# A change to a kernel

A Trainium2 kernel in raw Bass. Each change is traced through the code before it is run; then its result is given, and at the end why.

## The inputs

From the reference program:

~~~python
kernel_name = 'mk_decoder_preln_d1_seqx_r8_77fd4f'
~~~

The reference program's inputs, by name, type and shape:

~~~text
x: float32 [8, 128, 128]
ctx_1024: float32 [8, 128, 128]
mask_Bx1xSxS2_bk1: bool [8, 1, 128, 128]
L0_attn_Wq_w: float32 [128, 128]
L0_attn_Wq_b: float32 [128]
L0_attn_Wk_w: float32 [128, 128]
L0_attn_Wk_b: float32 [128]
L0_attn_Wv_w: float32 [128, 128]
L0_attn_Wv_b: float32 [128]
L0_attn_convq_w: float32 [128, 128, 3]
L0_attn_convq_b: float32 [128]
L0_attn_convk_w: float32 [128, 128, 3]
L0_attn_convk_b: float32 [128]
L0_attn_qproj_w: float32 [128, 256]
L0_attn_qproj_b: float32 [128]
L0_attn_kproj_w: float32 [128, 256]
L0_attn_kproj_b: float32 [128]
L0_attn_tau1_w: float32 [256, 1, 3]
L0_attn_tau1_b: float32 [256]
L0_attn_tau2_w: float32 [16, 256, 1]
L0_attn_tau2_b: float32 [16]
L0_attn_del1_w: float32 [256, 1, 3]
L0_attn_del1_b: float32 [256]
L0_attn_del2_w: float32 [16, 256, 1]
L0_attn_del2_b: float32 [16]
L0_attn_out_w: float32 [128, 128]
L0_attn_out_b: float32 [128]
L0_xattn_Wq: float32 [128, 128]
L0_xattn_bq: float32 [128]
L0_xattn_Wk: float32 [128, 128]
L0_xattn_bk: float32 [128]
L0_xattn_Wv: float32 [128, 128]
L0_xattn_bv: float32 [128]
L0_xattn_Wo: float32 [128, 128]
L0_xattn_bo: float32 [128]
L0_ffn_router_w: float32 [64, 128]
L0_ffn_e_bias: float32 [64]
L0_ffn_Wg: float32 [64, 128, 64]
L0_ffn_Wu: float32 [64, 128, 64]
L0_ffn_Wd: float32 [64, 64, 128]
L0_ffn_SWg: float32 [128, 128]
L0_ffn_SWu: float32 [128, 128]
L0_ffn_SWd: float32 [128, 128]
~~~

## The kernel

This version passes the check below. Parts that the changes do not touch are left out, as marked.

~~~python
from contextlib import ExitStack
import concourse.bass as bass
from concourse import mybir
F32 = mybir.dt.float32
F32R = mybir.dt.float32r
F16 = mybir.dt.float16
BF16 = mybir.dt.bfloat16
I32 = mybir.dt.int32
U8 = mybir.dt.uint8
ALU = mybir.AluOpType
ACT = mybir.ActivationFunctionType
AX = mybir.AxisListType
P = 128
B = 8
T = B * P
H, DK = 16, 8
G = 4
J = H // G
HALF = T // 2
E, I = 64, 64
PAIRS = E * I // P
GE = 8
# ... lines 23 to 25 left out
STEPS = 2 * B
# ... lines 27 to 31 left out
BODY = 8
# ... lines 33 to 36 left out
PACK_A = dict(ident=P, woT=P, ones_rows=1, wqT=P, wkT=P, wvT=P, cq=3 * P, ck=3 * P, qp1T=P, qp2T=P, kp1T=P, kp2T=P,
# ... lines 38 to 46 left out
def decoder_layer(nc, x, ctxT, mask, pack_a, pack_b, w3, outT):
    cols_a, n_a = columns(PACK_A)
    cols_b, n_b = columns(PACK_B)
    with ExitStack() as ctx:
        def sb(name, shape, dt=F32):
            return ctx.enter_context(nc.sbuf_tensor(name, shape, dt))
        def sem(name):
            return ctx.enter_context(nc.semaphore(name))
        bank = [ctx.enter_context(nc.psum_tensor(f"bank{i}", [P, 512], F32)) for i in range(8)]
        kept = 2 * P
        pa = sb("pa", [P, max(n_a, kept + E * I // 2)])
        pb = sb("pb", [P, n_b])
        A = lambda name: pa[:, cols_a[name][0]:cols_a[name][1]]
        Bw = lambda name: pb[:, cols_b[name][0]:cols_b[name][1]]
        ident = A("ident")
        ring = sb("ring", [P, RING, 3, P])
        xres = sb("xres", [P, B, P])
        xnT = sb("xnT", [P, B, P + 2])
# ... lines 65 to 68 left out
        xn = two[:, 1, :, :]
        masku = sb("masku", [P, B, P], U8)
# ... lines 71 to 76 stand in the diff
        foldq = sb("foldq", [P, 3, P])
        foldk = sb("foldk", [P, 3, P])
        foldb = sb("foldb", [P, 2])
        conv = sb("conv", [P, 4, B, P])
        probs = conv[:, :, :, :].rearrange("p a b t -> p (a b t)").rearrange("p (i j t) -> p i j t", i=8, j=J)
        tau2r = sb("tau2r", [P, 2, H, DK])
        edelta = sb("edelta", [P, B, H])
        qc = sb("qc", [P, B, P])
        kc = [qin[:, :, 1:1 + P], kin[:, :, 1:1 + P]]
        tauT = sb("tauT", [P, B, P])
        qhl = sb("qhl", [P, 2, B, P], F32R)
        khl = [sb(f"khl{n}", [P, 2, B, P], F32R) for n in range(2)]
        pick = sb("pick", [P, 4, G, P], F32R)
        qst = sb("qst", [P, G, B, P], F32R)
        kst = [sb(f"kst{n}", [P, G, B, P], F32R) for n in range(2)]
        kbd = sb("kbd", [P, 2, G, J, P], F32R)
        qbd = sb("qbd", [P, 2, G, J, P], F32R)
        vs = [sb(f"vs{n}", [P, B, H, DK + 1]) for n in range(2)]
# ... lines 95 to 100 left out
        xhl = khl[1][:, :, :, :].rearrange("p a b t -> p a (b t)")
        flat_tau, flat_q = (t[:, :, :].rearrange("p b t -> p (b t)") for t in (tauT, qc))
        flat_k = kin[:, :, :].rearrange("p b t -> p (b t)")
        HB, HE = B // 2, B // 2 * E
# ... lines 105 to 108 left out
        sfc = flat_k[:, 0:HE].rearrange("p (b g e) -> p b g e", b=HB, g=GE)
# ... lines 110 to 117 left out
        whigu, wlogu = (parts[:, 4 * i:4 * i + 4, :].rearrange("p (k m) c -> p k m c", k=2) for i in range(2))
        whid, wlod = (parts[:, 8 + 2 * i:10 + 2 * i, :] for i in range(2))
        sg = qin[:, :, 0:P]
        gu = conv[:, 0, :, :]
        hx = two[:, :, :, :].rearrange("p i (c b) t -> p (i c) b t", c=2)
        outs = qc[:, :, :].rearrange("p (c b) t -> p c (b t)", c=2)
        hhi = qbd[:, 0, :, :, :].rearrange("p g j t -> p g (j t)")
        hlo = qbd[:, 1, :, :, :].rearrange("p g j t -> p g (j t)")
        ld_x, ld_a, ld_b, ld_ctx, ld_mask = (sem(f"ld_{n}") for n in ("x", "a", "b", "ctx", "mask"))
# ... lines 127 to 132 stand in the diff
        bias_added = sem("bias_added")
        xT_done = sem("xT_done")
        xT_copied = sem("xT_copied")
# ... lines 136 to 140 left out
        v_copied = sem("v_copied")
        conv_part = sem("conv_part")
        conv_done = sem("conv_done")
        gelu_done = sem("gelu_done")
        tau_done = sem("tau_done")
        tau_ready = sem("tau_ready")
        delta_done = sem("delta_done")
        delta_sum = sem("delta_sum")
        delta_ready = sem("delta_ready")
        q_done = sem("q_done")
        q_ready = sem("q_ready")
# ... lines 152 to 155 left out
        khi_ready = sem("khi_ready")
        klo_ready = sem("klo_ready")
        qhi_ready = sem("qhi_ready")
        qlo_ready = sem("qlo_ready")
# ... lines 160 to 165 stand in the diff
        mask_ready = sem("mask_ready")
        const_ready = sem("const_ready")
        (scored, maxed, max_split, max_turned, qbd_high, qbd_ready, scoredT, exped, pv_done, o_copied, o_turned, normed,
# ... lines 169 to 176 left out
        xhi_ready = sem("xhi_ready")
        xlo_ready = sem("xlo_ready")
        x3T_ready = sem("x3T_ready")
        whigu_ready = sem("whigu_ready")
        wlogu_ready = sem("wlogu_ready")
# ... lines 182 to 184 left out
        ones_ready = sem("ones_ready")
        sel_ready = sem("sel_ready")
        bank4_zeroed = sem("bank4_zeroed")
        values_scaled = sem("values_scaled")
        coefb_done = sem("coefb_done")
        gate_done = sem("gate_done")
        up_done = sem("up_done")
        silu_done = sem("silu_done")
        gu_done = sem("gu_done")
        h_done = sem("h_done")
# ... lines 195 to 226 left out
        def add_bias(eng, bias, lo, hi, done):
            eng.wait_ge(xn_ready, done)
            eng.tensor_tensor(xres[:, lo:hi, :], xres[:, lo:hi, :],
                              bias.unsqueeze(1).broadcast_to([P, hi - lo, P]), ALU.add).then_inc(bias_added, 1)
# ... lines 231 to 236 stand in the diff
            for n in range(PEELED):
                body(0, n)
            with eng.Fori(0, TRIPS) as it:
                for k in range(PEELED, PEELED + BODY):
# ... lines 241 to 276 left out
        def _(pe):
            def half(t, c, shift=1):
                return t[:, 4 * c:4 * c + 4, shift:shift + P]
            def mm(out, lhsT, rhs, start=True, stop=True):
                return pe.matmul(out, lhsT, rhs, start=start, stop=stop)
# ... lines 282 to 286 left out
            def stack(out, m, hl, c, g, signal):
                mm(out[:, :], pick[:, m, g, :], hl[:, 0, 4 * c:4 * c + 4, :], True, False)
                mm(out[:, :], pick[:, m + 1, g, :], hl[:, 1, 4 * c:4 * c + 4, :], False, True).then_inc(signal, 1)
# ... lines 290 to 303 left out
            for c in range(2):
                mm(bank[7 - 7 * c][:, :], A("wkT"), half(xnT, c)).then_inc(in_done, 1)
            pe.wait_ge(fold_copied, 4)
            pe.wait_ge(in_copied, 2)
            for c in range(2):
# ... lines 309 to 314 stand in the diff
                    last = mm(bank[7 - 7 * c][:, :], foldk[:, k, :], half(kin, c, k), k == 0, k == 2)
# ... lines 316 to 368 stand in the diff
                if g == 0:
                    pe.wait_ge(kbd_ready[s % 2], 16 * J * (s // 2 + 1))
# ... lines 371 to 377 stand in the diff
                    pe.matmul(out[:, :].rearrange("p (g k) -> p g k", g=J), identb[:, :],
                              maskb[:, b, :].unsqueeze(1).broadcast_to([P, J, P]), start=True, stop=False)
                mm(out[:, :], qst[:, g, b, :], kbd[:, s % 2, g, :, :], n == 0, True).then_inc(scored, 1)
# ... lines 381 to 386 stand in the diff
                for g in range(G):
                    last = pe.matmul(bank[5][:, P * g:P * g + P], negmax[:, g, :], ident, start=False,
                                     stop=(g == G - 1), skip_group_check=True)
                last.then_inc(max_turned, 1)
# ... lines 391 to 411 left out
            def turn_out(s):
                pe.wait_ge(o_copied, s + 1)
                wait(pe, residual, s)
                for g in range(G):
                    last = pe.transpose(bank[6][:, P * g:P * g + P], oT[:, g, :], ident)
# ... lines 417 to 420 left out
                    .then_inc(on_turned, 1)
            def project(s):
# ... lines 423 to 453 stand in the diff
                    scores(s + 1, 0)
                if now:
# ... lines 456 to 465 stand in the diff
                    if early:
                        scores(s + 1, 2)
                    pv(s - 1, 2)
# ... lines 469 to 474 stand in the diff
                if early:
# ... lines 476 to 499 stand in the diff
                    turn_inputs(2, 0, bank[7])
                if s == STEPS - 1:
                    router_scores(0, bank[7])
                if s >= 1:
                    turn_on(s - 1)
            def accumulate_residual(b):
# ... lines 506 to 520 stand in the diff
                    last = pe.transpose(bank[7][:, :].bitcast(F16)[:, P * b:P * b + P],
                                        chl[:, b, :, :].rearrange("p a e -> p (a e)"), identh[:, :])
                last.then_inc(coefT_done, 1)
            def unit(it, k):
                n, pair = BODY * it + k, BODY // 2 * it + k // 2
                peeled = isinstance(it, int)
                c, w = k % 2, k // 2 % 2
                if not peeled or n < UNITS:
                    if peeled and n == 2:
                        pe.wait_ge(scores_ready, 2)
# ... lines 531 to 555 stand in the diff
                if not peeled or n >= LAG:
                    d, kd = BODY * it + (k - LAG), k - LAG
# ... lines 558 to 568 left out
        def _(act):
            def half(t, c, shift=0):
                return t[:, 4 * c:4 * c + 4, shift:shift + P]
            def four(b):
                return bank[b][:, :].rearrange("p (b t) -> p b t", b=4)
            def copy_inputs(n, c, b):
# ... lines 575 to 580 stand in the diff
                for r in range(2):
                    w0, b0 = cols_a[w][0] + 3 * r, cols_a[bias][0] + r
                    act.activation(conv[:, 2 * n + r, :, :], xnT[:, :, 0:P], ACT.Identity,
                                   bias=pa[:, b0:b0 + 1], scale=pa[:, w0:w0 + 1]).then_inc(conv_part, 1)
            def gelu(n):
                for r in range(2):
                    act.wait_ge(conv_done, 2 * n + r + 1)
                    act.activation(conv[:, 2 * n + r, :, :], conv[:, 2 * n + r, :, :], ACT.Gelu).then_inc(gelu_done, 1)
            def biased(dst, n, bias, banks):
                for c in range(2):
                    act.wait_ge(in_done, 2 * n + c + 1)
                    act.activation(half(dst, c, 1), four(banks[c]), ACT.Identity, bias=A(bias)).then_inc(in_copied, 1)
# ... lines 593 to 635 stand in the diff
                act.activation(oT[:, :, :].rearrange("p g t -> p (g t)"), bank[4][:, :], ACT.Copy)\
                    .then_inc(o_copied, 1)
# ... lines 638 to 660 left out
            def router_scores(c):
                act.wait_ge(logits_done, c + 1)
                act.activation(sc[:, 4 * c:4 * c + 4, :].rearrange("p b e -> p (b e)"), bank[7][:, 0:HE],
                               ACT.Sigmoid).then_inc(scores_ready, 1)
            def high_gate_up(pair, k):
                act.wait_ge(ld_w[k % RING], loaded(pair, k))
                act.activation(whigu[:, k % 2, :, :], ring[:, k % RING, 0:2, :], ACT.Copy).then_inc(whigu_ready, 1)
# ... lines 668 to 698 stand in the diff
                    expert_inputs(0, 7)
                if s == STEPS - 1:
# ... lines 701 to 707 left out
            def unit(it, k):
                n, pair, c = BODY * it + k, BODY // 2 * it + k // 2, k % 2
# ... lines 710 to 717 left out
                if isinstance(it, int) and n in (1, 2):
                    act.wait_ge(coefT_done, n)
                    tokens = slice(HALF * (n - 1), HALF * n)
                    act.activation(cT[:, tokens], bank[7][:, :].bitcast(F16)[:, tokens], ACT.Copy)\
# ... lines 722 to 728 stand in the diff
            over_units(act, unit, UNITS)
# ... lines 730 to 734 left out
        def _(dve):
            link, steps = chain(dve, dve_step)
            def stats_of(b):
                link(dve.bn_stats(stats[:, b, :], xres[:, b, :]))
                dve.bn_aggr(mv[:, b, :], stats[:, b, :]).then_inc(stats_ready, 1)
            def half(t, c, shift=0):
                return t[:, 4 * c:4 * c + 4, shift:shift + P]
            def four(b):
# ... lines 743 to 752 stand in the diff
            for n, (dst, proj) in enumerate(((foldq, "qp1T"), (foldk, "kp1T"))):
                dve.wait_ge(folded, n + 1)
                link(dve.tensor_copy(dst[:, :, :].rearrange("p k o -> p (k o)"), bank[2 + n][:, 0:3 * P]))
                dve.tensor_tensor(dst[:, 1, :], dst[:, 1, :], A(proj), ALU.add).then_inc(fold_copied, 1)
# ... lines 757 to 768 left out
            later_taps(0, "tau1")
            later_taps(1, "del1")
# ... lines 771 to 779 left out
            def values(n, bias, base):
                for c in range(2):
                    dve.wait_ge(v_done, base + c + 1)
                    for b in range(4 * c, 4 * c + 4):
                        last = dve.tensor_tensor(
                            vs[n][:, b, :, 0:DK],
                            bank[1 + c][:, P * (b % 4):P * (b % 4) + P].rearrange("p (h d) -> p h d", h=H),
                            bias.rearrange("p (h d) -> p h d", h=H), ALU.add)
                    last.then_inc(v_copied, 1)
            for c in range(2):
                dve.wait_ge(q_done, c + 1)
# ... lines 791 to 824 stand in the diff
                dve.tensor_reduce(rawmax[:, s % 2, g, :].unsqueeze(2), bank[i % 2][:, :].rearrange("p (j k) -> p j k", j=J),
# ... lines 826 to 833 left out
            def queries_with_max(s):
                dve.wait_ge(max_turned, s + 1)
                wait(dve, scoredT, G * (s - 1))
                for j in range(2, J):
                    r = slice(32 * j, 32 * j + 32)
                    last = dve.tensor_copy(qbd[r, s % 2, :, j, :], bank[5][r, :].rearrange("p (g t) -> p g t", g=G))
                last.then_inc(qbd_ready, 1)
            def norm(s):
# ... lines 842 to 844 left out
                wait(dve, on_turned, s)
                dve.tensor_tensor(on[:, :, :], o[:, :, 0:DK], rec[:, :].unsqueeze(2).broadcast_to([P, H, DK]),
                                  ALU.mult).then_inc(normed, 1)
# ... lines 848 to 855 stand in the diff
            def low_gate_up(pair, k):
                dve.wait_ge(whigu_ready, pair + 1)
                dve.tensor_tensor(wlogu[:, k % 2, :, :], ring[:, k % RING, 0:2, :], whigu[:, k % 2, :, :].bitcast(F32),
                                  ALU.subtract).then_inc(wlogu_ready, 1)
            def down_weights(pair, k):
                dve.wait_ge(ld_w[k % RING], loaded(pair, k))
                dve.tensor_copy(whid[:, k % 2, :], ring[:, k % RING, 2, :]).then_inc(whid_ready, 1)
# ... lines 863 to 878 stand in the diff
                taken[0] += n
                return flat_k[:, taken[0] - n:taken[0]]
            pairs = lambda w: scratch(NG * w).rearrange("p (n e) -> p n e", e=w)
# ... lines 882 to 888 stand in the diff
                                       Bw("e_bias").unsqueeze(1).broadcast_to([P, HB, E]), ALU.add))
                s8 = sfc[:, :, :, :].rearrange("p b g e -> p (b g) e")
                dve.tensor_tensor(a4, s8[:, :, 0:4], s8[:, :, 4:8], ALU.max).then_inc(dve_step, 1)
                steps[0] += 1
                link(dve.tensor_tensor(b4, s8[:, :, 0:4], s8[:, :, 4:8], ALU.min))
                hi, lo = a4, b4
                for width, (nh, t1, t2, nl) in rounds:
                    for out, half_of, op in ((nh, hi, ALU.max), (t1, hi, ALU.min), (t2, lo, ALU.max)):
                        dve.tensor_tensor(out, half_of[:, :, 0:width], half_of[:, :, width:2 * width], op)\
                            .then_inc(dve_step, 1)
                        steps[0] += 1
                    dve.wait_ge(dve_step, steps[0])
                    link(dve.tensor_tensor(nl, t1, t2, ALU.max))
# ... lines 902 to 907 stand in the diff
                dve.tensor_tensor(gcmp[:, 0, :, :, :], other, own, ALU.is_gt).then_inc(dve_step, 1)
                steps[0] += 1
                link(dve.tensor_tensor(gcmp[:, 1, :, :, :], other, own, ALU.is_equal))
                dve.wait_ge(ones_ready, 3 + GE)
                lowb = low[:, :, :].rearrange("p g f -> p (g f)").unsqueeze(1).broadcast_to([P, HB, GE * GE])
                f2 = lambda i: gcmp[:, i, :, :, :].rearrange("p b g f -> p b (g f)")
                link(dve.tensor_tensor(f2(2), f2(1), lowb, ALU.mult))
# ... lines 915 to 920 stand in the diff
                bs = slice(HB * c, HB * c + HB)
                for b in range(HB):
                    dve.max(top8[:, b, :], masked[:, b, :]).then_inc(dve_step, 1)
                steps[0] += HB
                dve.wait_ge(dve_step, steps[0])
                for b in range(HB):
                    dve.match_replace(replaced[:, b, :], top8[:, b, :], masked[:, b, :], -3e38).then_inc(dve_step, 1)
                steps[0] += HB
                dve.wait_ge(dve_step, steps[0])
                link(dve.tensor_tensor(coef[:, :, :], replaced[:, :, :], masked[:, :, :], ALU.not_equal))
                link(dve.tensor_tensor(coef[:, :, :], coef[:, :, :], sc[:, bs, :], ALU.mult))
                link(dve.tensor_reduce(wsum, coef[:, :, :], AX.X, ALU.add))
                link(dve.tensor_scalar(wsum, wsum, 1e-20, None, ALU.add))
                link(dve.reciprocal(wsum, wsum))
                link(dve.tensor_scalar(wsum, wsum, ROUTE_SCALE, None, ALU.mult))
                link(dve.tensor_tensor(coef[:, :, :], coef[:, :, :], wsum.unsqueeze(2).broadcast_to([P, HB, E]),
                                       ALU.mult))
                link(dve.tensor_copy(chl[:, bs, 0, :], coef[:, :, :]))
# ... lines 939 to 948 stand in the diff
                if s < STEPS:
                    split_max(s)
                if early:
                    maximum(s + 1, 0)
                if s < STEPS:
# ... lines 954 to 967 stand in the diff
                    maximum(s + 1, 2)
                    maximum(s + 1, 3)
                if s == STEPS - 1:
                    low_gate_up(0, 0)
# ... lines 972 to 980 stand in the diff
            choose_experts(1)
            def unit(it, k):
# ... lines 983 to 989 stand in the diff
                    wait(dve, down_done, n + (-3))
                    down_weights(pair, k // 2)
                dve.wait_ge(gu_done, n + 1)
# ... lines 993 to 998 left out
        def _(pool):
# ... lines 1000 to 1006 left out
            pool.memset(negmax[:, :, :], 0.0).then_inc(ones_ready, 1)
            pool.memset(qbd[:, :, :, :, :].bitcast(F32), 0.0).then_inc(rows_ready, 1)
            pool.memset(low[:, :, :], 0.0).then_inc(ones_ready, 1)
# ... lines 1010 to 1015 stand in the diff
                    pool.wait_ge(khi_ready, 2 * n + c + 1)
                    b4 = slice(4 * c, 4 * c + 4)
                    pool.tensor_tensor(khl[n][:, 1, b4, :], kc[n][:, b4, :], khl[n][:, 0, b4, :].bitcast(F32),
                                       ALU.subtract).then_inc(klo_ready, 1)
            pool.wait_ge(ld_mask, 16)
            pool.tensor_scalar(maskb[:, :, :], masku[:, :, :], MASKED, None, ALU.mult).then_inc(mask_ready, 1)
# ... lines 1022 to 1038 stand in the diff
                pool.wait_ge(x3T_ready, c + 1)
                pool.tensor_tensor(xhl[:, 1, HALF * c:HALF * c + HALF].rearrange("p (b t) -> p b t", b=4),
                                   xnT[:, 4 * c:4 * c + 4, 1:1 + P],
# ... lines 1042 to 1063 left out
        ones_rows=col(np.float32(np.arange(P) % 32 < 2)), wqT=att("Wq_w").T, wkT=att("Wk_w").T, wvT=att("Wv_w").T,
# ... lines 1065 to 1067 left out
        tau1=att("tau1_w").reshape(P, 6), tau1b=att("tau1_b").reshape(P, 2),
        del1=att("del1_w").reshape(P, 6), del1b=att("del1_b").reshape(P, 2),
        tau2T=second(att("tau2_w")), del2T=second(att("del2_w")),
        bq=col(att("Wq_b")), bk=col(att("Wk_b")), cqb=col(att("convq_b")), ckb=col(att("convk_b")),
# ... lines 1072 to 1094 left out
~~~

## The check

Each version is built for the chip and then run in the instruction-level simulator with its race detector on. The run must end, and the outputs must be finite and agree with the reference within bounds. A version can fail by a data race, a semaphore race, a deadlock, NaN or inf, wrong values, a read of memory that it has not written, or a refusal by the build. The simulator fills memory that was never written with NaN and refuses most reads of bytes that still belong to an earlier tile.

## Change 1, to the kernel above

~~~diff
--- before.py
+++ after.py
@@ -71,6 +71,7 @@
         maskb = sb("maskb", [P, B, P], BF16)
         identb = sb("identb", [P, P], BF16)
         identr = sb("identr", [P, P], F32R)
+        warm = sb("warm", [P, 1])
         stats = sb("stats", [P, B, 6])
         mv = sb("mv", [P, B, 2])
         nwt = sb("nwt", [P, 4, B])
@@ -127,6 +128,7 @@
         ld_w = [sem(f"ld_w{i}") for i in range(RING)]
         dve_step = sem("dve_step")
         pool_step = sem("pool_step")
+        warmed = sem("warmed")
         pads_ready = sem("pads_ready")
         xn_ready = sem("xn_ready")
         stats_ready = sem("stats_ready")
@@ -160,6 +162,7 @@
         q_stacked = sem("q_stacked")
         k_stacked = sem("k_stacked")
         qst_ready = sem("qst_ready")
+        qst_odd = sem("qst_odd")
         kst_ready = sem("kst_ready")
         kbd_ready = [sem(f"kbd_ready{i}") for i in range(2)]
         picks_ready = sem("picks_ready")
@@ -231,6 +234,8 @@
         def wait(eng, signal, value):
             if not isinstance(value, int) or value > 0:
                 eng.wait_ge(signal, value)
+        LATER = [(what, 0, 1, g) for g in range(G) for what in "qk"] + [("k", 1, c, g) for c in range(2) for g in range(G)]
+        AT_STEP = {0: LATER[0:4], 1: LATER[4:8], 2: LATER[8:10], 3: LATER[10:12], 4: LATER[12:14], 5: LATER[14:16]}
         def loaded(pair, k):
             return 16 * (pair // RING) + 16 if isinstance(pair, int) else 4 * (pair - k) + 16 * (k // RING) + 16
         def over_units(eng, body, last):
@@ -309,6 +314,12 @@
                 for k in range(3):
                     last = mm(bank[5 + c][:, :], foldq[:, k, :], half(qin, c, k), k == 0, k == 2)
                 last.then_inc(q_done, 1)
+            pe.wait_ge(gelu_done, 2)
+            pe.wait_ge(const_ready, 1)
+            for c in range(2):
+                for r in range(2):
+                    last = mm(bank[3 + c][:, :], tau2r[:, r, :, :], conv[:, r, 4 * c:4 * c + 4, :], r == 0, r == 1)
+                last.then_inc(tau_done, 1)
             pe.wait_ge(in_copied, 4)
             for c in range(2):
                 for k in range(3):
@@ -316,53 +327,48 @@
                 last.then_inc(k_done, 1)
             for c in range(2):
                 mm(bank[1 + c][:, :], Bw("wk"), ctxs[:, 4 * c:4 * c + 4, :]).then_inc(k2_done, 1)
-            pe.wait_ge(gelu_done, 2)
-            pe.wait_ge(const_ready, 1)
-            for c in range(2):
-                for r in range(2):
-                    last = mm(bank[3 + c][:, :], tau2r[:, r, :, :], conv[:, r, 4 * c:4 * c + 4, :], r == 0, r == 1)
-                last.then_inc(tau_done, 1)
             for b in range(B):
                 if b % 4 == 0:
                     pe.wait_ge(khi_ready, 3 + b // 4)
                 last = mm(bank[1 + b // 4][:, P * (b % 4):P * (b % 4) + P], xnT[:, b, 1:1 + P], A("wvT"))
                 if b % 4 == 3:
                     last.then_inc(v_done, 1)
-            pe.wait_ge(picks_ready, 1)
-            def stacks(c):
-                for g in range(G):
-                    i = G * c + g
-                    if g == 0:
-                        pe.wait_ge(qlo_ready, c + 1)
-                        pe.wait_ge(klo_ready, c + 1)
-                        pe.wait_ge(q_ready, 2)
-                        pe.wait_ge(khi_ready, 2)
-                    wait(pe, qst_ready, i - 1)
-                    stack(bank[5 + i % 2], 0, qhl, c, g, q_stacked)
-                    wait(pe, kst_ready, i - 1)
-                    stack(bank[7 - 7 * (i % 2)], 2, khl[0], c, g, k_stacked)
-            stacks(0)
             pe.wait_ge(gelu_done, 4)
-            pe.wait_ge(tau_ready, 2)
+            pe.wait_ge(tau_ready, 1)
             d0 = cols_a["del2T"][0]
             for b in range(B):
                 for r in range(2):
                     last = mm(bank[3][:, H * b:H * b + H], conv[:, 2 + r, b, :], pa[:, d0 + H * r:d0 + H * r + H],
                               r == 0, r == 1)
             last.then_inc(delta_done, 1)
+            pe.wait_ge(picks_ready, 1)
+            pe.wait_ge(q_ready, 2)
+            pe.wait_ge(khi_ready, 2)
+            pe.wait_ge(qlo_ready, 1)
+            pe.wait_ge(klo_ready, 1)
+            for g in range(G):
+                wait(pe, qst_ready, g - 1)
+                stack(bank[5 + g % 2], 0, qhl, 0, g, q_stacked)
+                wait(pe, kst_ready, g - 1)
+                stack(bank[7 - 7 * (g % 2)], 2, khl[0], 0, g, k_stacked)
             for b in range(B):
                 if b % 4 == 0:
                     pe.wait_ge(v_copied, b // 4 + 1)
                 last = mm(bank[1 + b // 4][:, P * (b % 4):P * (b % 4) + P], ctxs[:, b, :], Bw("wv"))
                 if b % 4 == 3:
                     last.then_inc(v_done, 1)
-            stacks(1)
-            pe.wait_ge(klo_ready, 4)
-            for c in range(2):
-                for g in range(G):
-                    i = G * (2 + c) + g
-                    pe.wait_ge(kst_ready, i - 1)
-                    stack(bank[7 - 7 * (i % 2)], 2, khl[1], c, g, k_stacked)
+            def later_stack(what, n, c, g):
+                i = LATER.index((what, n, c, g))
+                if i == 0:
+                    pe.wait_ge(qlo_ready, 2)
+                    pe.wait_ge(klo_ready, 4)
+                else:
+                    what_, n_, c_, g_ = LATER[i - 1]
+                    pe.wait_ge(qst_ready if what_ == "q" else kst_ready, G * (2 * n_ + c_) + g_ + 1)
+                if what == "q":
+                    stack(bank[7], 0, qhl, c, g, q_stacked)
+                else:
+                    stack(bank[7], 2, khl[n], c, g, k_stacked)
             def scores(s, g):
                 n, b = s // B, s % B
                 i = G * s + g
@@ -371,7 +377,7 @@
                     if n == 0:
                         pe.wait_ge(qst_ready, G * (b // 4 + 1))
                 if n == 1 and b % 4 == 0:
-                    pe.wait_ge(qst_ready, G * (2 + b // 4) + g + 1)
+                    pe.wait_ge(qst_odd if g % 2 else qst_ready, (0 if g % 2 else 2 * G) + 2 * (b // 4) + g // 2 + 1)
                 wait(pe, maxed, i - 1)
                 out = bank[i % 2]
                 if n == 1:
@@ -381,6 +387,7 @@
             def turn_max(s):
                 wait(pe, qbd_high, s)
                 wait(pe, qbd_ready, s)
+                wait(pe, qst_odd, {8: 2, 12: 4}.get(s, 0))
                 pe.matmul(bank[5][:, :], identr[:, :], qst[:, :, s % B, :], start=True, stop=False,
                           skip_group_check=True)
                 pe.wait_ge(max_split, s + 1)
@@ -423,31 +430,34 @@
                 pe.wait_ge(on_copied, s + 1)
                 mm(bank[6][:, P:2 * P], onT[:, :], A("woT") if s < B else Bw("wo")).then_inc(projected, 1)
             def second_inputs(c):
-                pe.wait_ge(qst_ready, G * (2 + c))
+                pe.wait_ge(kst_ready, 4 * G)
+                pe.wait_ge(qst_ready, 2 * G + 2 * c)
                 turn_inputs(1, c, bank[7])
             def second_queries(c):
                 pe.wait_ge(xT_copied, 3 + c)
                 mm(bank[7][:, :], Bw("wq"), half(xnT, c)).then_inc(q_done, 1)
             def second_stack(c, g):
                 pe.wait_ge(qlo_ready, 3 + c)
-                wait(pe, qst_ready, G * (2 + c) + g)
-                stack(bank[7], 0, qhl, c, g, q_stacked)
+                if g == 2:
+                    pe.wait_ge(qst_ready, 2 * G + 2 * c + 1)
+                if g == 3:
+                    pe.wait_ge(qst_odd, 2 * c + 1)
+                stack(bank[7 - 2 * (g % 2)], 0, qhl, c, g, q_stacked)
             r0, r1 = cols_b["routerT"]
             def router_scores(c, out):
                 pe.wait_ge(x3T_ready, c + 1)
                 for b in range(4 * c, 4 * c + 4):
                     last = mm(out[:, E * (b % 4):E * (b % 4) + E], xnT[:, b, 1:1 + P], pb[:, r0:r1])
                 last.then_inc(logits_done, 1)
-            pe.wait_ge(kst_ready, 4 * G)
+            pe.wait_ge(kst_ready, G)
+            pe.wait_ge(qst_ready, G)
             pe.wait_ge(v_copied, 4)
             pe.wait_ge(delta_sum, 1)
-            pe.wait_ge(bank4_zeroed, 1)
-            pe.wait_ge(values_scaled, 1)
-            pe.wait_ge(mask_ready, 1)
             for g in range(G):
                 scores(0, g)
             for s in range(STEPS + 1):
                 now, ahead = s < STEPS, s + 1 < STEPS
+                more = [lambda e=e: later_stack(*e) for e in AT_STEP.get(s, [])]
                 inputs, making = {6: 0, 10: 1}.get(s), {7: 0, 11: 1}.get(s)
                 early = ahead and making is None
                 if early:
@@ -456,10 +466,17 @@
                     turn_max(s)
                 if early:
                     scores(s + 1, 1)
+                if more:
+                    more.pop(0)()
                 if making is not None:
                     second_queries(making)
                 if s >= 2:
                     project(s - 2)
+                if s == 1:
+                    pe.wait_ge(bank4_zeroed, 1)
+                    pe.wait_ge(values_scaled, 1)
+                if s == B - 2:
+                    pe.wait_ge(mask_ready, 1)
                 if s >= 1:
                     pv(s - 1, 0)
                     pv(s - 1, 1)
@@ -469,6 +486,8 @@
                     pv(s - 1, 3)
                 elif early:
                     scores(s + 1, 2)
+                if len(more) > 1:
+                    more.pop(0)()
                 if now:
                     scoresT(s, 0)
                     scoresT(s, 1)
@@ -476,24 +495,28 @@
                     scores(s + 1, 3)
                     if s >= 1:
                         turn_out(s - 1)
+                if len(more) > 1:
+                    more.pop(0)()
                 if making is not None:
                     second_stack(making, 0)
+                    second_stack(making, 1)
                 if now:
                     scoresT(s, 2)
                 if making is not None:
-                    second_stack(making, 1)
                     scores(s + 1, 0)
+                    second_stack(making, 2)
+                    scores(s + 1, 1)
                 if now:
                     scoresT(s, 3)
                 if making is not None:
-                    second_stack(making, 2)
-                    scores(s + 1, 1)
+                    second_stack(making, 3)
                 if s >= 1 and not early:
                     turn_out(s - 1)
                 if making is not None:
-                    second_stack(making, 3)
                     scores(s + 1, 2)
                     scores(s + 1, 3)
+                if more:
+                    more.pop(0)()
                 if inputs is not None:
                     second_inputs(inputs)
                 if s == STEPS - 2:
@@ -506,15 +529,30 @@
                 pe.wait_ge(residual, B + b + 1)
                 pe.matmul(bank[b // 4][:, P * (b % 4):P * (b % 4) + P], xres[:, b, :], ident,
                           start=(b % 4 == 0), stop=False, skip_group_check=True)
+            def products(pair, n, k):
+                c, w = k % 2, k // 2 % 2
+                xh, xl = xhl[:, 0, HALF * c:HALF * c + HALF], xhl[:, 1, HALF * c:HALF * c + HALF]
+                if c == 0:
+                    pe.wait_ge(wlogu_ready, pair + 1)
+                for m, (out, signal, used) in enumerate((
+                        (bank[2 + c], gate_done, silu_done), (bank[4 + c], up_done, gu_done))):
+                    wait(pe, used, n + (-1))
+                    mm(out[:, :], whigu[:, w, m, :], xh, True, False)
+                    mm(out[:, :], whigu[:, w, m, :], xl, False, False)
+                    mm(out[:, :], wlogu[:, w, m, :], xh, False, True).then_inc(signal, 1)
+            project(STEPS - 1)
+            pe.wait_ge(xhi_ready, 1)
+            pe.wait_ge(xlo_ready, 1)
+            pe.wait_ge(exped, G * STEPS)
+            pe.wait_ge(o_copied, STEPS)
+            products(0, 0, 0)
             pe.wait_ge(maxed, G * STEPS)
-            for b in range(B - 1):
+            for b in range(B):
                 accumulate_residual(b)
-            project(STEPS - 1)
-            pe.wait_ge(exped, G * STEPS)
             turn_inputs(2, 1, bank[3])
             router_scores(1, bank[7])
-            accumulate_residual(B - 1)
-            pe.wait_ge(o_copied, STEPS)
+            pe.wait_ge(xhi_ready, 2)
+            pe.wait_ge(xlo_ready, 2)
             def turn_coefficients(c):
                 pe.wait_ge(coef_ready, c + 1)
                 for b in range(4 * c, 4 * c + 4):
@@ -531,25 +569,15 @@
                         turn_coefficients(0)
                     if peeled and n == 3:
                         turn_coefficients(1)
-                    xh, xl = xhl[:, 0, HALF * c:HALF * c + HALF], xhl[:, 1, HALF * c:HALF * c + HALF]
-                    if c == 0:
-                        pe.wait_ge(wlogu_ready, pair + 1)
-                    if peeled and n < 2:
-                        pe.wait_ge(xhi_ready, n + 1)
-                        pe.wait_ge(xlo_ready, n + 1)
-                    for m, (out, signal, used) in enumerate((
-                            (bank[2 + c], gate_done, silu_done), (bank[4 + c], up_done, gu_done))):
-                        wait(pe, used, n + (-1))
-                        mm(out[:, :], whigu[:, w, m, :], xh, True, False)
-                        mm(out[:, :], whigu[:, w, m, :], xl, False, False)
-                        mm(out[:, :], wlogu[:, w, m, :], xh, False, True).then_inc(signal, 1)
+                    if not peeled or n > 0:
+                        products(pair, n, k)
                     if peeled and n == 2:
                         pe.wait_ge(coefT_ready, 1)
                         pe.wait_ge(sel_ready, 1)
                     if peeled and n == 3:
                         pe.wait_ge(coefT_ready, 2)
                     if not peeled or n >= 2:
-                        wait(pe, h_done, n + (-1))
+                        wait(pe, h_done, n + (-3))
                         e0 = BODY * it + (2 * (k // 2) - 2)
                         pe.matmul(bank[6 + c][:, :], sel[:, bass.ds(e0, 2), :].rearrange("p e i -> p (e i)"),
                                   cT[:, HALF * c:HALF * c + HALF], start=True, stop=True).then_inc(coefb_done, 1)
@@ -575,6 +603,7 @@
                 act.wait_ge(xT_done, 2 * n + c + 1)
                 act.activation(half(xnT, c, 1), four(b), ACT.Copy).then_inc(xT_copied, 1)
             act.wait_ge(pads_ready, 6)
+            act.activation(warm[:, :], xnT[:, 0, 0:1], ACT.Gelu).then_inc(warmed, 1)
             copy_inputs(0, 0, 0)
             copy_inputs(0, 1, 1)
             def first_taps(n, w, bias):
@@ -593,43 +622,40 @@
             def keys(n, c, b, bias):
                 act.activation(half(kc[n], c), four(b), ACT.Identity, bias=bias).then_inc(k_ready, 1)
                 act.activation(half(khl[n][:, 0, :, :], c), four(b), ACT.Identity, bias=bias).then_inc(khi_ready, 1)
-            def stacked_keys(n, c, g):
-                i = G * (2 * n + c) + g
-                act.wait_ge(k_stacked, i + 1)
-                act.activation(half(kst[n][:, g, :, :], c), four(7 - 7 * (i % 2)), ACT.Identity,
+            def stacked_keys(n, c, g, b=7):
+                act.wait_ge(k_stacked, G * (2 * n + c) + g + 1)
+                act.activation(half(kst[n][:, g, :, :], c), four(b), ACT.Identity,
                                bias=A("ones_rows")).then_inc(kst_ready, 1)
             act.wait_ge(ld_a, 16)
+            act.wait_ge(xT_copied, 2)
+            first_taps(0, "tau1", "tau1b")
             biased(qin, 0, "bq", (5, 6))
-            first_taps(0, "tau1", "tau1b")
+            first_taps(1, "del1", "del1b")
             biased(kin, 1, "bk", (7, 0))
-            first_taps(1, "del1", "del1b")
+            gelu(0)
+            gelu(1)
             act.wait_ge(q_done, 2)
             for c in range(2):
                 act.wait_ge(k_done, c + 1)
                 keys(0, c, 7 - 7 * c, foldb[:, 1:2])
-            gelu(0)
             act.wait_ge(ld_b, 16)
             for c in range(2):
                 act.wait_ge(k2_done, c + 1)
                 keys(1, c, 1 + c, Bw("bk"))
-            gelu(1)
             for c in range(2):
                 act.wait_ge(tau_done, c + 1)
                 act.activation(half(tauT, c), four(3 + c), ACT.Sigmoid, bias=A("tau2b")).then_inc(tau_ready, 1)
             def high_queries(c):
                 act.wait_ge(q_ready, c + 1)
                 act.activation(half(qhl[:, 0, :, :], c), half(qc, c), ACT.Copy).then_inc(qhi_ready, 1)
+            act.wait_ge(delta_sum, 1)
+            act.activation(edelta[:, :, :], edelta[:, :, :], ACT.Sigmoid).then_inc(delta_ready, 1)
             high_queries(0)
             high_queries(1)
-            for g in range(G):
-                stacked_keys(0, 0, g)
-            act.wait_ge(delta_sum, 1)
-            act.activation(edelta[:, :, :], edelta[:, :, :], ACT.Sigmoid).then_inc(delta_ready, 1)
             act.wait_ge(delta_ready, 1)
             act.activation(edelta[:, :, :], edelta[:, :, :], ACT.Exp).then_inc(delta_ready, 1)
-            for n, c in ((0, 1), (1, 0), (1, 1)):
-                for g in range(G):
-                    stacked_keys(n, c, g)
+            for g in range(G):
+                stacked_keys(0, 0, g, 7 - 7 * (g % 2))
             def copy_o(s):
                 act.wait_ge(pv_done, G * s + G)
                 wait(act, o_turned, s)
@@ -668,31 +694,42 @@
             def second_stacked(c, g):
                 act.wait_ge(q_stacked, G * (2 + c) + g + 1)
                 act.activation(half(qst[:, g, :, :], c), four(7), ACT.Copy).then_inc(qst_ready, 1)
+            def later_stacked(what, n, c, g):
+                if what == "q":
+                    act.wait_ge(q_stacked, G * c + g + 1)
+                    act.activation(half(qst[:, g, :, :], c), four(7), ACT.Copy).then_inc(qst_ready, 1)
+                else:
+                    stacked_keys(n, c, g)
             for s in range(STEPS + 1):
                 inputs, making = {6: 0, 10: 1}.get(s), {7: 0, 11: 1}.get(s)
+                more = [lambda e=e: later_stacked(*e) for e in AT_STEP.get(s, [])]
                 if s < STEPS:
                     queries_with_max(s)
+                if more:
+                    more.pop(0)()
                 if making is not None:
                     act.wait_ge(q_done, 3 + making)
-                    act.activation(half(qc, making), four(7), ACT.Identity, bias=Bw("bq")).then_inc(q_ready, 1)
                     act.activation(half(qhl[:, 0, :, :], making), four(7), ACT.Identity, bias=Bw("bq"))\
                         .then_inc(qhi_ready, 1)
                 if s >= 1:
                     copy_o(s - 1)
+                if len(more) > 1:
+                    more.pop(0)()
                 if s < STEPS:
                     exponential(s, 0)
                     exponential(s, 1)
+                if len(more) > 1:
+                    more.pop(0)()
                 if making is not None:
                     second_stacked(making, 0)
                 if s < STEPS:
                     exponential(s, 2)
                 if making is not None:
-                    second_stacked(making, 1)
+                    second_stacked(making, 2)
                 if s < STEPS:
                     exponential(s, 3)
-                if making is not None:
-                    second_stacked(making, 2)
-                    second_stacked(making, 3)
+                if more:
+                    more.pop(0)()
                 if inputs is not None:
                     copy_inputs(1, inputs, 7)
                 if s == STEPS - 2:
@@ -722,7 +759,10 @@
                         .then_inc(coefT_ready, 1)
             def high_product(it, k):
                 n, c = BODY * it + k, k % 2
-                act.wait_ge(h_done, BODY * it + (k + 1))
+                if isinstance(it, int) and n < 2:
+                    act.wait_ge(gu_done, n + 1)
+                else:
+                    act.wait_ge(h_done, BODY * it + (k - 1))
                 wait(act, down_done, BODY * it + (k - 3))
                 act.activation(hhi[:, k % 4, :].rearrange("p (b t) -> p b t", b=4), hx[:, k % 4, :, :],
                                ACT.Copy).then_inc(hhi_ready, 1)
@@ -743,10 +783,13 @@
                 return bank[b][:, :].rearrange("p (b t) -> p b t", b=4)
             dve.wait_ge(ld_x, 16)
             for b in range(B):
-                stats_of(b)
+                dve.bn_stats(stats[:, b, :], xres[:, b, :]).then_inc(dve_step, 1)
+            steps[0] += B
+            dve.wait_ge(dve_step, steps[0])
+            for b in range(B):
+                dve.bn_aggr(mv[:, b, :], stats[:, b, :]).then_inc(stats_ready, 1)
             normalise(dve, link, 0, 0, B, True)
             dve.wait_ge(ld_a, 16)
-            add_bias(dve, A("bo"), 0, B, B)
             t0 = cols_a["tau2T"][0]
             dve.tensor_copy(tau2r[:, :, :, :].rearrange("p r h d -> p (r h) d"),
                             pa[:, t0:t0 + 2 * H].unsqueeze(2).broadcast_to([P, 2 * H, DK])).then_inc(const_ready, 1)
@@ -791,34 +834,21 @@
                 dve.wait_ge(tau_ready, c + 1)
                 dve.scalar_tensor_tensor(out=half(qc, c), in0=four(5 + c), scalar=foldb[:, 0:1], in1=half(tauT, c),
                                          op0=ALU.add, op1=ALU.mult).then_inc(q_ready, 1)
-            def stacked_queries(c, g):
-                i = G * c + g
-                dve.wait_ge(q_stacked, i + 1)
-                dve.tensor_copy(half(qst[:, g, :, :], c), four(5 + i % 2)).then_inc(qst_ready, 1)
             def low_queries(n, c):
                 dve.wait_ge(qhi_ready, 2 * n + c + 1)
                 dve.tensor_tensor(half(qhl[:, 1, :, :], c), half(qc, c), half(qhl[:, 0, :, :], c).bitcast(F32),
                                   ALU.subtract).then_inc(qlo_ready, 1)
-            low_queries(0, 0)
-            low_queries(0, 1)
-            for g in range(G):
-                stacked_queries(0, g)
-            values(0, A("bv"), 0)
             dve.wait_ge(delta_done, 1)
             dve.tensor_tensor(edelta[:, :, :], bank[3][:, 0:B * H].rearrange("p (b h) -> p b h", b=B),
                               A("del2b").unsqueeze(1).broadcast_to([P, B, H]), ALU.add).then_inc(delta_sum, 1)
+            low_queries(0, 0)
+            values(0, A("bv"), 0)
+            for g in range(G):
+                dve.wait_ge(q_stacked, g + 1)
+                dve.tensor_copy(half(qst[:, g, :, :], 0), four(5 + g % 2)).then_inc(qst_ready, 1)
+            low_queries(0, 1)
             dve.wait_ge(ld_b, 16)
             values(1, Bw("bv"), 2)
-            for g in range(G):
-                stacked_queries(1, g)
-            dve.wait_ge(ones_ready, 3)
-            dve.wait_ge(delta_ready, 2)
-            dve.wait_ge(v_copied, 2)
-            v0 = vs[0][:, :, :, :].rearrange("p b h d -> p (b h) d")
-            dve.tensor_tensor(v0, v0, edelta[:, :, :].rearrange("p b h -> p (b h)").unsqueeze(2)
-                              .broadcast_to([P, B * H, DK + 1]), ALU.mult).then_inc(values_scaled, 1)
-            dve.wait_ge(tau_ready, 2)
-            dve.memset(bank[4][:, :], 0.0).then_inc(bank4_zeroed, 1)
             def maximum(s, g):
                 i = G * s + g
                 dve.wait_ge(scored, i + 1)
@@ -848,8 +878,7 @@
             def add_residual(s):
                 b = s % B
                 dve.wait_ge(projected, s + 1)
-                if s >= B:
-                    dve.wait_ge(bias_added, 2 + b // 4)
+                dve.wait_ge(bias_added, 1 if s < B else 2 + b // 4)
                 dve.tensor_tensor(xres[:, b, :], xres[:, b, :], bank[6][:, P:2 * P], ALU.add).then_inc(residual, 1)
                 dve.wait_ge(residual, s + 1)
                 stats_of(b)
@@ -863,16 +892,13 @@
                 dve.wait_ge(whid_ready, pair + 1)
                 dve.tensor_tensor(wlod[:, k % 2, :], ring[:, k % RING, 2, :], whid[:, k % 2, :].bitcast(F32),
                                   ALU.subtract).then_inc(wlod_ready, 1)
-            def product(n, k):
+            def product(n, k, out):
                 c = k % 2
                 dve.wait_ge(silu_done, n + 1)
                 dve.wait_ge(up_done, n + 1)
-                dve.tensor_tensor(gu[:, 4 * c:4 * c + 4, :], sg[:, 4 * c:4 * c + 4, :], four(4 + c), ALU.mult)\
-                    .then_inc(gu_done, 1)
+                return dve.tensor_tensor(out, sg[:, 4 * c:4 * c + 4, :], four(4 + c), ALU.mult).then_inc(gu_done, 1)
             def shared_unit(n):
-                product(n, n)
-                dve.wait_ge(gu_done, n + 1)
-                dve.tensor_copy(hx[:, n, :, :], gu[:, 4 * n:4 * n + 4, :]).then_inc(h_done, 1)
+                product(n, n, hx[:, n, :, :])
             NG = HB * GE
             taken = [HE]
             def scratch(n):
@@ -882,7 +908,7 @@
             a4, b4 = pairs(4), pairs(4)
             rounds = [(w, [pairs(w) for _ in range(4)]) for w in (2, 1)]
             gs, rank, chosen, wsum = scratch(NG).rearrange("p (b g) -> p b g", g=GE), scratch(NG), scratch(NG), scratch(HB)
-            def choose_groups(c):
+            def tournament(c):
                 bs = slice(HB * c, HB * c + HB)
                 dve.wait_ge(scores_ready, c + 1)
                 link(dve.tensor_tensor(sfc[:, :, :, :].rearrange("p b g e -> p b (g e)"), sc[:, bs, :],
@@ -902,6 +928,7 @@
                     hi, lo = nh, nl
                 link(dve.tensor_tensor(gs, hi[:, :, 0].rearrange("p (b g) -> p b g", g=GE),
                                        lo[:, :, 0].rearrange("p (b g) -> p b g", g=GE), ALU.add))
+            def choose_groups(c):
                 flat = lambda i: gcmp[:, i, :, :, :].rearrange("p b g f -> p (b g) f")
                 other = gs.unsqueeze(2).broadcast_to([P, HB, GE, GE])
                 own = gs.unsqueeze(3).broadcast_to([P, HB, GE, GE])
@@ -915,6 +942,7 @@
                 link(dve.tensor_tensor(f2(0), f2(0), f2(2), ALU.add))
                 link(dve.tensor_reduce(rank, flat(0), AX.X, ALU.add))
                 link(dve.tensor_scalar(chosen, rank, TOP_GROUPS - 0.5, None, ALU.is_lt))
+                s8 = sfc[:, :, :, :].rearrange("p b g e -> p (b g) e")
                 m3 = masked[:, :, :].rearrange("p b (g e) -> p (b g) e", g=GE)
                 link(dve.tensor_tensor(m3, s8, chosen.unsqueeze(2).broadcast_to([P, NG, E // GE]), ALU.mult))
             def choose_experts(c):
@@ -939,10 +967,20 @@
                 dve.tensor_tensor(chl[:, bs, 1, :], coef[:, :, :], chl[:, bs, 0, :], ALU.subtract)\
                     .then_inc(coef_ready, 1)
                 dve.wait_ge(coef_ready, c + 1)
+            def second_stacked(c, g):
+                dve.wait_ge(q_stacked, G * (2 + c) + g + 1)
+                dve.tensor_copy(half(qst[:, g, :, :], c), four(5)).then_inc(qst_odd, 1)
             dve.wait_ge(rows_ready, 3)
             dve.wait_ge(ones_ready, 3)
             for g in range(G):
                 maximum(0, g)
+            dve.wait_ge(delta_ready, 2)
+            dve.wait_ge(v_copied, 2)
+            v0 = vs[0][:, :, :, :].rearrange("p b h d -> p (b h) d")
+            dve.tensor_tensor(v0, v0, edelta[:, :, :].rearrange("p b h -> p (b h)").unsqueeze(2)
+                              .broadcast_to([P, B * H, DK + 1]), ALU.mult).then_inc(values_scaled, 1)
+            dve.wait_ge(tau_ready, 2)
+            dve.memset(bank[4][:, :], 0.0).then_inc(bank4_zeroed, 1)
             for s in range(STEPS + 1):
                 ahead = s + 1 < STEPS
                 early = ahead and s not in (7, 11)
@@ -954,14 +992,24 @@
                     queries_with_max(s)
                 if early:
                     maximum(s + 1, 1)
+                if ahead and not early:
+                    c = 0 if s == 7 else 1
+                    dve.wait_ge(qhi_ready, 3 + c)
+                    dve.scalar_tensor_tensor(out=half(qhl[:, 1, :, :], c), in0=four(7), scalar=Bw("bq"),
+                                             in1=half(qhl[:, 0, :, :], c).bitcast(F32), op0=ALU.add,
+                                             op1=ALU.subtract).then_inc(qlo_ready, 1)
                 if s >= 2:
                     add_residual(s - 2)
                 if early:
                     maximum(s + 1, 2)
                     maximum(s + 1, 3)
                 elif ahead:
+                    second_stacked(c, 1)
                     maximum(s + 1, 0)
                     maximum(s + 1, 1)
+                    second_stacked(c, 3)
+                if s == STEPS:
+                    tournament(0)
                 if s >= 1:
                     norm(s - 1)
                 if ahead and not early:
@@ -972,9 +1020,10 @@
                     low_gate_up(1, 1)
                     down_weights(0, 0)
             choose_groups(0)
-            choose_experts(0)
             add_residual(STEPS - 1)
             normalise(dve, link, 2, 4, B, True)
+            choose_experts(0)
+            tournament(1)
             choose_groups(1)
             shared_unit(0)
             shared_unit(1)
@@ -983,7 +1032,7 @@
                 n, pair, c = BODY * it + k, BODY // 2 * it + k // 2, k % 2
                 if isinstance(it, int) and n < 2:
                     return
-                product(n, k)
+                product(n, k, gu[:, 4 * c:4 * c + 4, :])
                 if c == 0 and (not isinstance(it, int) or pair < PAIRS):
                     low_gate_up(pair + 1, k // 2 + 1)
                 if c == 1:
@@ -1010,6 +1059,8 @@
             pool.wait_ge(ones_ready, 4)
             for g in range(1, GE):
                 pool.memset(low[:, g, 0:g], 1.0).then_inc(ones_ready, 1)
+            pool.wait_ge(ld_a, 16)
+            add_bias(pool, A("bo"), 0, B, B)
             for n in range(2):
                 for c in range(2):
                     pool.wait_ge(k_ready, 2 * n + c + 1)
@@ -1022,17 +1073,13 @@
             link, steps = chain(pool, pool_step)
             pool.wait_ge(exped, G)
             pool.wait_ge(qbd_ready, 1)
+            pool.wait_ge(bias_added, 1)
             link(pool.tensor_tensor(i2[:, :], ident[:, 0:E], ident[:, E:2 * E], ALU.add))
             pool.tensor_copy(sel[:, :, :], i2[:, :].unsqueeze(2).broadcast_to([P, E, I])).then_inc(sel_ready, 1)
             pool.wait_ge(ld_b, 16)
             for c in range(2):
                 normalise(pool, link, 1, 4 * c, 4 * c + 4, False)
                 add_bias(pool, Bw("bo"), 4 * c, 4 * c + 4, B + 4 * c + 4)
-                pool.wait_ge(qhi_ready, 3 + c)
-                pool.wait_ge(q_ready, 3 + c)
-                b4 = slice(4 * c, 4 * c + 4)
-                pool.tensor_tensor(qhl[:, 1, b4, :], qc[:, b4, :], qhl[:, 0, b4, :].bitcast(F32),
-                                   ALU.subtract).then_inc(qlo_ready, 1)
             normalise(pool, link, 2, 0, 4, False)
             for c in range(2):
                 pool.wait_ge(xhi_ready, c + 1)
~~~

### Trace

1. The diff, in order.
   - `warm` [P,1] is new; semaphores `warmed` and `qst_odd` are new.
   - `LATER` and `AT_STEP` spread 16 stacks over steps 0 to 5.
   - PE: tau product (banks 3, 4) moves before the k convolution; delta waits `tau_ready` 1; only c=0 stacks stay in the prologue.
   - PE: `later_stack` uses bank 7; `second_stack` alternates banks 7 and 5; waits on `mask_ready`, `bank4_zeroed` and `values_scaled` move into the loop.
   - PE tail: `products(0, 0, 0)` runs early; the `h_done` wait becomes n-3.
   - ACT: warm Gelu, reordered prologue, `later_stacked`, no second write of `qc`, `high_product` counts shifted.
   - DVE: batched `bn_stats`, `add_bias` removed, second low queries read bank 7, `shared_unit` writes `hx` directly, `tournament` split out.
   - Pool: first `add_bias` and a `bias_added` wait gained; second low queries lost.

2. `act.activation(warm[:, :], xnT[:, 0, 0:1], ACT.Gelu)` follows `act.wait_ge(pads_ready, 6)`. Is column 0 written? `copy_inputs` fills columns from 1, so column 0 is a pad, by its name what `pads_ready` covers; the pad writes are left out. Nothing reads `warm` or waits on `warmed`.

3. Batched statistics: eight `bn_stats` raise `dve_step` by 8, `steps[0] += B`, one wait, then eight `bn_aggr`. The Trainium skill (VectorE) warns that the pipeline drain does not protect a same-engine read after write; the semaphore wait here does.

4. First bias on Pool: `add_bias(pool, A("bo"), 0, B, B)` waits `xn_ready` 8, so the normalisation has read `xres`. `add_residual` waits `bias_added` 1 for s < 8, then 2 and 3. All three increments come from Pool in program order. Operands are SBUF, legal for that engine.

5. Tau and delta: the tau product writes banks 3 and 4 after `fold_copied` 4. Delta writes bank 3 after `tau_ready` 1, which is ACT's read of bank 3 (c=0). Bank 4 is cleared only after `tau_ready` 2. ACT's wait for `delta_sum` needs DVE's wait for `delta_done`, which needs keys already issued by ACT. No cycle.

6. Bank 7 in steps 0 to 5. `LATER[0]` = (q,0,1,0) waits `qlo_ready` 2 and `klo_ready` 4; the previous user of bank 7 is covered by `kst_ready` 4. `LATER[1]` = (k,0,1,0) waits `qst_ready` 4*1+0+1 = 5; `LATER[2]` waits `kst_ready` 5. `LATER[15]` = (k,1,1,3) waits `kst_ready` 4*3+2+1 = 15. With four entries the pops leave 3, 2, 1, 0; with two they leave 1, then 0. ACT pops in matching places. `qst_ready` reaches 8 in step 1, before `scores(4)` in step 3. The DVE increments 1 to 4 precede ACT's fifth, because PE waits `qst_ready` G first.

7. Step 7, second queries: `q_done` 3; ACT writes the high part (`qhi_ready` 3); DVE reads `four(7)` as its single PSUM input with `Bw("bq")`; `qlo_ready` 3 precedes the overwrite of bank 7. Stack g=2 waits `qst_ready` 9, g=3 waits `qst_odd` 1. `scores(8, g)` waits 9, odd 1, 10, odd 2. `turn_max(8)` waits `qst_odd` 2 before reusing bank 5. At s=11 and 12 these become 11, 3, 12, 4. Bank 5 at g=1 needs both readers of `turn_max(7)` done; `scoresT` reads `qbd` and its waits are left out. The ACT and DVE orders match the PE order.

8. Which constants do the moved stacks read? `stacked_keys` uses `bias=A("ones_rows")`, a column of `pa`. In `PACK_A` the order is `ident=P, woT=P, ones_rows=1`. Packed in that order, `ones_rows` is column 256, the first after `kept = 2 * P`. The buffer is sized `max(n_a, kept + E * I // 2)`: 2048 words past `kept`, exactly 64*64 two-byte elements, the size of `sel` [P, E, I] at two bytes. The name `kept` and that size say that `pa` is reused from column 256 by `sel`. The view's own line and the body of `columns` are left out; the sizes are the evidence.

9. When is `sel` written? Pool does `pool.wait_ge(exped, G)`, `pool.wait_ge(qbd_ready, 1)`, `pool.wait_ge(bias_added, 1)`, then `pool.tensor_copy(sel[:, :, :], ...)`. Before the change every `stacked_keys` call preceded ACT's first exponential in program order, so `exped` 4 meant that the reads of `ones_rows` were over. Now only the four c=0 keys and `LATER[1]` precede exponential (0,0). `LATER[3]` is ACT's last pop of step 0, after exponential (0,3); `LATER[5]` and `LATER[7]` are read in step 1, and `LATER[8]` to `LATER[15]` in steps 2 to 5.

10. Could another wait order those reads before `sel`? Pool's preceding work ends with `klo_ready` and `mask_ready`. The next wait printed after the copy is `ld_b`. No `kst_ready` wait stands on Pool here. The new `bias_added` wait covers only Pool's own read of `bo`. In the other direction, ACT does not wait for `sel_ready` before its step 1 key copies. The accesses are unordered both ways, and on almost any timing Pool's 4096-element write lands before step 5. The bias would then be an element pair of `sel`, in place of the 0/1 rows: wrong values as well as a race.

11. Tail, briefly. `h_done` now starts at unit 2: after unit n it is n-1, so PE's n-3 means unit n-2 and ACT's n-1 means unit n. Units 0 and 1 use `gu_done`. `products(0, 0, 0)` writes banks 2 and 4 after `exped` 64 and `o_copied` 16; inputs are guarded by `xhi_ready` 1, `xlo_ready` 1 and `wlogu_ready` 1. Bank 3 is reused after `xhi_ready` 2. `tournament(0)` needs `scores_ready` 1, issued in step 15, and `choose_groups` defines its own `s8`. `mask_ready` is awaited in step 6, before `scores(8)` in step 7.

12. Weighing: the semaphore counts and banks that are printed hold. The fault is Pool's `sel` copy against ACT's late reads of `A("ones_rows")`, unordered on every schedule if `sel` lies from `kept` on, as the size of `pa` indicates. The race detector should meet that during the first steps, before any output comparison could show wrong values. The residual doubt is the unprinted view line.

Verdict before the run: it fails with a data race (chance of passing: 12 in 100).

### Result

The version failed with a data race.

~~~text
RaceCondition: Single-core race (core 0)
WRITE(pa) without proper synchronization with prior op READ(pa) which is Activation instruction #43, but this WRITE is only synchronized with Activation instructions through #42.
Prior Instruction I-1925 : ACT Activation wait:S[k_stacked]>=6 out=[dt.float32r@kst0_set+1536:[[4096, 128], [1, 512]]] in=[dt.float32@bank7_set:[[512, 128], [1, 512]], dt.float32@pa_set+256:[[2304, 128], [1, 1]], 1, 0] func=ActivationFunctionType.Identity  update:S[kst_ready]++1
Current Instruction I-3526 :  PL TensorCopy wait:S[pool_step]>=1 out=[dt.float16@pa_set+512:[[4608, 128], [1, 4096]]] in=[dt.float32@i2_set:[[64, 128], [1, 64], [0, 64]]]  update:S[sel_ready]++1
~~~

## Trying a fix

Steps 8 to 10 found this. I-3526 is Pool's `sel` copy, fp16 offset 512, hence `pa` column 256; I-1925, ACT #43 with `k_stacked` 6, is a `later_stacked` key reading `ones_rows` there. Pool must await all 4 + 12 = 16 `kst_ready` increments.

~~~diff
--- before.py
+++ after.py
@@ -1074,4 +1074,5 @@
             pool.wait_ge(exped, G)
             pool.wait_ge(qbd_ready, 1)
+            pool.wait_ge(kst_ready, 4 * G)
             pool.wait_ge(bias_added, 1)
             link(pool.tensor_tensor(i2[:, :], ident[:, 0:E], ident[:, E:2 * E], ALU.add))
~~~

All 16 increments of `kst_ready` come from ACT, each from a read of `ones_rows`, so the final count orders every such read before `sel`. The last key copy is in step 5; the printed work through that step needs nothing that Pool makes afterwards, and step 6 already waits for the same count, so a deadlock is unlikely. The main risk is a second fault in left-out lines, such as the waits of `scoresT` around bank 5. Chance of passing: 84 in 100.

The patched version passed the check.

The pass confirms that `pool.wait_ge(kst_ready, 4 * G)` orders the `sel` copy after the key reads in the simulator; the patched version was not run on a chip. It cures the fault. It gives up the overlap of steps 1 to 5 with the `sel` copy. The cause's "must" is too strong: placing `sel` beyond `ones_rows`, with `kept = 2 * P + 1` in place of `2 * P`, should cure the fault too.

## Why change 1 failed

A write into reused memory needs an order after the last read of the old contents. The rule comes from the message and from the Trainium skill, The Big Picture: engines run independently, and unsynchronized access to the same memory is a real hazard. Before the change every key copy preceded ACT's first exponential, so Pool's `exped, G` covered them all. A chip could be harmed too, since later keys could take `sel` data as bias (not run).

The trace in hindsight. Steps 8 to 10 decided it, and they hold. Step 8 could not see the left-out view line and inferred the place of `sel` from the size of `pa`; the message settles it, and its row of 2304 words is 256 + 2048. Step 9 had named `LATER[3]` as a late read, and that is the read reported. Step 7 left the `scoresT` waits on unseen lines and step 2 the pad writes; the pass of the patched version finds no fault there in the simulator.

To carry over. When reads of a constant move later, look for a buffer that reuses its columns, and check that the overwriting engine's waits still cover the last moved read. The size expression of the shared buffer can reveal such reuse.
